# A change to a kernel

A Trainium2 kernel in Tile for eight cores. Each change is traced through the code before it is run; then its result is given, and at the end why.

## The inputs

From the reference program:

~~~python
kernel_name = 'mk_sandwich_d2_jaxref_r8_917bb6'
~~~

The reference program's inputs, by name, type and shape, before any split over the cores:

~~~text
L0_attn_x: bfloat16 [2, 1024, 256]
L0_attn_wq_codes: bfloat16 [256, 2048]
L0_attn_wq_scales: bfloat16 [8, 2048]
L0_attn_bq: bfloat16 [2048]
L0_attn_wk_codes: bfloat16 [256, 2048]
L0_attn_wk_scales: bfloat16 [8, 2048]
L0_attn_bk: bfloat16 [2048]
L0_attn_wv_codes: bfloat16 [256, 2048]
L0_attn_wv_scales: bfloat16 [8, 2048]
L0_attn_bv: bfloat16 [2048]
L0_attn_wo_codes: bfloat16 [2048, 256]
L0_attn_wo_scales: bfloat16 [64, 256]
L0_attn_bo: bfloat16 [256]
L0_ffn_gate_w: bfloat16 [704, 256]
L0_ffn_up_w: bfloat16 [704, 256]
L0_ffn_down_w: bfloat16 [256, 704]
L0_ffn_gate_s: bfloat16 [704]
L0_ffn_up_s: bfloat16 [704]
L0_ffn_down_s: bfloat16 [256]
L1_attn_w_attn: bfloat16 [256, 768]
L1_attn_b_attn: bfloat16 [768]
L1_attn_w_proj: bfloat16 [256, 256]
L1_attn_b_proj: bfloat16 [256]
L1_ffn_gate_w: bfloat16 [16, 256]
L1_ffn_Wg: bfloat16 [16, 256, 128]
L1_ffn_Wu: bfloat16 [16, 256, 128]
L1_ffn_Wd: bfloat16 [16, 128, 256]
L1_ffn_sWg: bfloat16 [256, 256]
L1_ffn_sWu: bfloat16 [256, 256]
L1_ffn_sWd: bfloat16 [256, 256]
~~~

## The kernel

This version passes the check below. Parts that the changes do not touch are left out, as marked.

~~~python
import math
from concourse import mybir
import concourse.bass as bass
AF = mybir.ActivationFunctionType
OP = mybir.AluOpType
BF = mybir.dt.bfloat16
F32 = mybir.dt.float32
I32 = mybir.dt.int32
ALL = ("core_a", "core_b", "hbm")
G8 = [list(range(8))]
EPS = 1e-5
def input_shard_spec():
    return {
        "L0_attn_wq_codes": (None, ALL), "L0_attn_wq_scales": (None, ALL), "L0_attn_bq": (ALL,),
        "L0_attn_wk_codes": (None, ALL), "L0_attn_wk_scales": (None, ALL), "L0_attn_bk": (ALL,),
        "L0_attn_wv_codes": (None, ALL), "L0_attn_wv_scales": (None, ALL), "L0_attn_bv": (ALL,),
    }
class Model:
    TICK, PHASE = 3413.0, 1580.0
    def __init__(self):
        self.free = {"PE": 0.0, "ACT": 0.0, "DVE": 0.0, "POOL": 0.0}
        self.writes, self.reads, self.born = {}, {}, {}
        self.columns = {}
        self.last_end = 0.0
        self.count = 0
        self.silu = False
    def span(self, ap):
        dims = list(ap.ap)
        row = dims[0][0] or 1
        lo = ap.offset % row if row > 1 else ap.offset
        return ap.tensor.name, lo, lo + 1 + sum((n - 1) * st for (st, n) in dims[1:])
    def access(self, table, ap):
        name, lo, hi = self.span(ap)
        return max([0.0] + [t for (a, b, t) in table.get(name, ()) if a < hi and lo < b])
    def note(self, table, ap, t):
        name, lo, hi = self.span(ap)
        lst = table.setdefault(name, [])
        lst[:] = [(a, b, u) for (a, b, u) in lst if not (lo <= a and b <= hi)]
        lst.append((lo, hi, t))
    def idle_at(self, name):
        return max([self.born.get(name, 0.0)] + [t for tb in (self.writes, self.reads) for (_, _, t) in tb.get(name, ())])
    def column_time(self, t):
        k = int((t - self.PHASE) // self.TICK)
        if self.columns.get(k - 1, 0) < 2600:
            return 0.8333
        return 0.4167 if self.columns.get(k - 2, 0) < 2600 else 0.5128
# ... lines 47 to 79 left out
        print("OP", eng, op, int(start), int(end - start), outs[0].tensor.name)
# ... lines 81 to 87 left out
    def __init__(self, eng, model, real):
        self._e, self._m, self._r = eng, model, real
# ... lines 90 to 106 left out
def kernel(tc, ins, outs):
    nc = tc.nc
    M = Model()
    V, S, T, P = (Engine(e, M, r) for (e, r) in (("DVE", nc.vector), ("ACT", nc.scalar), ("PE", nc.tensor), ("POOL", nc.gpsimd)))
    SY = nc.sync
    x = ins["L0_attn_x"]
    out = outs[0]
    with tc.sbuf_pool(name="cst", bufs=1) as cst, tc.sbuf_pool(name="wk", bufs=2) as wk, \
            tc.sbuf_pool(name="sm", bufs=2) as sm, tc.psum_pool(name="ps", bufs=2) as ps:
        held = {"S": [], "W": [], "B": []}
        BUFS = {"S": 2, "W": 2, "B": 1}
# ... lines 118 to 121 left out
        def free_at(tag):
            if len(held[tag]) < BUFS[tag]:
                return 0.0
            if held[tag][0] in opened:
                return 1e9
            return max([M.idle_at(held[tag][0])] + [max(M.access(M.writes, f[1]), M.free["DVE"]) + (1300 if f[2] == 1.03 else 600) for f in pend if f[0] == held[tag][0]])
        def defer(bank, ap, fn, prio=1.05, item=None):
            pend.append((bank, ap, prio, fn, item or cur[0]))
        def issue(f):
            pend.remove(f)
            was, cur[0] = cur[0], f[4]
            before, M.last_end = M.last_end, 0.0
            f[3]()
            ended[f[4]] = max(ended.get(f[4], 0.0), M.last_end)
            cur[0], M.last_end = was, max(before, M.last_end)
        def flush(match=lambda f: True):
            while any(match(f) for f in pend):
                issue(next(f for f in pend if match(f)))
        def flush_mine():
            flush(lambda f: f[4] == cur[0])
        def bank_of(tag, shape, dt):
            if len(held[tag]) == BUFS[tag]:
                assert held[tag][0] not in opened
                flush(lambda f: f[0] == held[tag][0])
            t = ps.tile(shape, dt, name="ps" + tag, tag=tag, bufs=BUFS[tag])
            M.born[t.tensor.name] = free_at(tag)
            held[tag].append(t.tensor.name)
            if len(held[tag]) > BUFS[tag]:
                held[tag].pop(0)
            return t
        def psS(dt=F32, w=1024):
            return bank_of("S", [128, w], dt)
        def psW(shape, dt=F32):
            return bank_of("W", shape, dt)
        bankA = ps.tile([128, 256], F32, name="psA", tag="A", bufs=1)
        def psA(shape, dt=F32):
            v = bankA[0:shape[0], 0:256]
            if dt != F32:
                v = v.bitcast(dt)
            v = v[:, 0:math.prod(shape[1:])]
            if len(shape) == 3:
                v = v.rearrange("p (a b) -> p a b", a=shape[1])
            elif len(shape) == 4:
                v = v.rearrange("p (a b c) -> p a b c", a=shape[1], b=shape[2])
            return v
        def psB(shape, dt=F32):
            return bank_of("B", shape, dt)
        turn = [0, True]
        def psF(shape, dt=F32):
            turn[0] += 1
            return psB(shape, dt) if turn[1] and turn[0] % 3 == 0 else psW(shape, dt)
        identb = cst.tile([128, 128], BF, name="identb")
        identf = cst.tile([128, 128], F32, name="identf")
        maskb = cst.tile([128, 128], BF, name="maskb")
        onesr = cst.tile([1, 128], BF, name="onesr")
        ones = cst.tile([128, 1], BF, name="ones")
        cTs = [cst.tile([128, 128], BF, name=f"cT{b}") for b in range(2)]
        nhalf = cst.tile([128, 8], F32, name="nhalf")
# ... lines 180 to 188 left out
        xb = [cst.tile([128, 8, 256], BF, name=f"xb{b}") for b in range(2)]
# ... lines 190 to 193 left out
        def load_w(m):
            wc[m] = cst.tile([128, 2, 256], BF, name=f"wc{m}")
            scl[m] = cst.tile([128, 256], BF, name=f"scl{m}")
            SY.dma_start(out=wc[m][:], in_=ins[f"L0_attn_w{m}_codes"][:, :].rearrange("(p n) f -> p n f", p=128))
            SY.dma_start(out=scl[m][:], in_=ins[f"L0_attn_w{m}_scales"][:, :].unsqueeze(1).to_broadcast([8, 16, 256]))
        load_w("k")
        load_w("q")
        bqk = cst.tile([128, 3, 2], BF, name="bqk")
# ... lines 202 to 208 left out
        bqkf = cst.tile([128, 3, 2], F32, name="bqkf")
        warm = psW([128, 512])
        wsrc = cst.tile([128, 512], BF, name="wsrc")
# ... lines 212 to 214 left out
        gT = cst.tile([128, 2, 704], BF, name="gT")
        uT = cst.tile([128, 2, 704], BF, name="uT")
        dT = cst.tile([128, 6, 256], BF, name="dT")
# ... lines 218 to 223 left out
        rgT = cst.tile([128, 2, 16], BF, name="rgT")
        SY.dma_start_transpose(out=rgT[:], in_=ins["L1_ffn_gate_w"][:, :])
        dsb = cst.tile([128, 256], BF, name="dsb")
        gub = wk.tile([128, 2, 704], BF, name="gub", tag="OR", bufs=2)
# ... lines 228 to 230 left out
        woc = cst.tile([128, 16, 256], BF, name="woc")
        wos = [wk.tile([128, 8, 256], BF, name="wos", tag="R8", bufs=2) for _ in range(2)]
# ... lines 233 to 237 left out
        bor = cst.tile([1, 256], BF, name="bor")
        SY.dma_start(out=bor[:], in_=ins["L0_attn_bo"][:].unsqueeze(0))
        pid = SY.partition_id()
        xo = [cst.tile([128, 256], BF, name=f"xo{b}") for b in range(2)]
        for b in range(2):
            SY.dma_start(out=xo[b][:], in_=x[b, bass.ds(pid * 128, 128), :])
        wa = cst.tile([128, 2, 3, 32], BF, name="wa")
# ... lines 245 to 248 left out
        ba = cst.tile([64, 2], BF, name="ba")
# ... lines 250 to 253 left out
        bvl = cst.tile([128, 32], BF, name="bvl")
        SY.dma_start(out=bvl[:], in_=bav[2, bass.ds(pid * 32, 32)].partition_broadcast(128))
        wp = cst.tile([128, 2, 256], BF, name="wp")
        SY.dma_start(out=wp[:], in_=ins["L1_attn_w_proj"][:, :].rearrange("(n p) f -> p n f", p=128))
        bpr = cst.tile([1, 256], BF, name="bpr")
        SY.dma_start(out=bpr[:], in_=ins["L1_attn_b_proj"][:].unsqueeze(0))
        Wg = cst.tile([128, 18, 2, 128], BF, name="Wg")
        Wu = cst.tile([128, 18, 2, 128], BF, name="Wu")
        Wd = cst.tile([128, 18, 256], BF, name="Wd")
        w = wc
        wo = woc
        waq = cst.tile([128, 2, 2, 64], BF, name="waq")
        kz = cst.tile([128, 1024], BF, name="kz")
        baf = cst.tile([64, 2], F32, name="baf")
        rgTf = cst.tile([128, 2, 16], F32, name="rgTf")
        def wprep(m):
            V.tensor_tensor(w[m][:], wc[m][:], scl[m][:].unsqueeze(1).to_broadcast([128, 2, 256]), OP.mult)
        def prep_wo():
            for i in range(0, 16, 2):
                V.tensor_tensor(wo[:, i:i + 2, :], woc[:, i:i + 2, :], wos[i // 8][:, i % 8:i % 8 + 2, :], OP.mult)
                yield 0, 500, 450
        def prep_rest():
            for (W, i) in ((gT, 0), (uT, 1)):
                for c in range(2):
                    P.tensor_tensor(W[:, c, :], W[:, c, :], gub[:, i, :], OP.mult)
                    yield 1700
            P.tensor_scalar(dsb[:], dsb[:], 0.5, None, OP.mult)
            yield 300
            for i in range(6):
                P.tensor_tensor(dT[:, i, :], dT[:, i, :], dsb[:], OP.mult)
                yield 625
        def load_moe():
# ... lines 286 to 300 left out
        def prep_l1():
            qz[0] = wk.tile([128, 2, 1024], BF, name="qz", tag="xT")
# ... lines 303 to 314 left out
        rl = cst.tile([128, 64], F32, name="rl")
        rl0 = rl[:, 0:32].rearrange("p (b h q) -> p b h q", b=2, h=2)
        rl1 = rl[:, 32:64].rearrange("p (b q h) -> p b q h", b=2, h=2)
        def rstd_of(mv, n):
            ve = sm.tile([128, n], F32, name="ve", tag=f"ve{n}", bufs=4)
            V.tensor_scalar(ve[:], mv[:, :, 1], EPS, None, OP.add)
            rs = sm.tile([128, n], F32, name="rs", tag=f"rs{n}", bufs=8)
            P.tensor_tensor(rs[:], ve[:], nhalf[:, 0:n], OP.pow)
            return rs
        def ln_stats(src):
            st = sm.tile([128, 6], F32, name="st", bufs=4)
            V.bn_stats(st[:], src)
            mv = sm.tile([128, 1, 2], F32, name="mv", bufs=8)
            V.bn_aggr(mv[:, 0, :], st[:])
            return mv, rstd_of(mv, 1)
        def ln_apply(dst, src, mv, rs):
            V.tensor_scalar(dst, src, mv[:, 0, 0:1], rs[:, 0:1], OP.subtract, OP.mult)
        def a2a(dst, src, pat, stream, kind, parts=((0, 128),)):
            with tc.collective(replica_groups=G8, shared_outs=[dst], sems=len(parts), stream=stream) as cc:
                incs = [cc.remote_dma_broadcast_einops(dst[p0:p1], src[p0:p1], remote_sem=sem, **{kind: pat}) for (sem, (p0, p1)) in zip(cc.sems, parts)]
                for (sem, inc, (p0, p1)) in zip(cc.sems, incs, parts):
                    cc.wait_inc(sem, inc, acquire=[dst[p0:p1]])
            t = max(M.access(M.writes, src) + 100, M.free["POOL"]) + 600 + dst.free_size() * dst.partition_size() * 2 / 360.0 + 1000
            M.free["POOL"] = max(M.free["POOL"], M.access(M.writes, src) + 150)
            M.note(M.writes, dst, t)
            M.last_end = max(M.last_end, t)
        qT, kT, vA, xTs = {}, {}, {}, {}
        def l0_ln(b):
            early = b == 0
            xn = xb[b]
            st = sm.tile([128, 8, 6], F32, name="st8", bufs=2)
            mv = sm.tile([128, 8, 2], F32, name="mv8", bufs=2)
            nm = sm.tile([128, 8], F32, name="nm8", bufs=2)
            xT = wk.tile([128, 2, 1024], BF, name="xT")
            xTs[b] = xT
            rs = [None, None]
            def stats(hf):
                for i in range(hf * 4, hf * 4 + 4):
                    V.bn_stats(st[:, i, :], xb[b][:, i, :])
                for i in range(hf * 4, hf * 4 + 4):
                    V.bn_aggr(mv[:, i, :], st[:, i, :])
                rs[hf] = rstd_of(mv[:, hf * 4:hf * 4 + 4, :], 4)
            def norm(hf):
                r = rs[hf]
                if early:
                    V.scalar_tensor_tensor(nm[:, hf * 4:hf * 4 + 4], mv[:, hf * 4:hf * 4 + 4, 0], -1.0, r[:], OP.mult, OP.mult)
                for i in range(4):
                    ii = hf * 4 + i
                    if early and i >= 2:
                        S.activation(out=xn[:, ii, :], in_=xb[b][:, ii, :], func=AF.Identity,
                                     scale=r[:, i:i + 1], bias=nm[:, ii:ii + 1])
                    else:
                        V.tensor_scalar(xn[:, ii, :], xb[b][:, ii, :], mv[:, ii, 0:1], r[:, i:i + 1], OP.subtract, OP.mult)
            def trans(hf):
                pt = psF([128, 2, 512], BF)
                for i in range(4):
                    for c in range(2):
                        T.transpose(pt[:, c, i * 128:i * 128 + 128], xn[:, hf * 4 + i, :].rearrange("p (d n) -> p n d", n=2)[:, c, :], identb[:])
                if early:
                    S.copy(xT[:, 0, hf * 512:hf * 512 + 512], pt[:, 0, :])
                    V.tensor_copy(xT[:, 1, hf * 512:hf * 512 + 512], pt[:, 1, :])
                else:
                    V.tensor_copy(xT[:, :, hf * 512:hf * 512 + 512], pt[:])
            qT[b] = wk.tile([128, 2, 1024], BF, name="qT")
            kT[b] = wk.tile([128, 2, 1024], BF, name="kT")
            vA[b] = wk.tile([128, 8, 2, 130], BF, name="vA")
            if early:
                S.copy(bqkf[:], nhalf[:, 0:6].rearrange("p (a b) -> p a b", a=3))
                stats(0)
                stats(1)
                norm(0)
                wprep("k")
                wprep("q")
                trans(0)
                P.memset(vA[b][:, :, :, 128:129], 1.0)
                P.tensor_copy(bqkf[:], bqk[:])
                P.memset(kz[64:128, :], 0.0)
                norm(1)
                for _ in l0_qk(0, 0, [("k", 0), ("q", 0)], act=(("q", 0),)):
                    flush()
                trans(1)
            else:
                P.memset(vA[b][:, :, :, 128:129], 1.0)
                for hf in range(2):
                    for i in range(hf * 4, hf * 4 + 4):
                        V.bn_stats(st[:, i, :], xb[b][:, i, :])
                        V.bn_aggr(mv[:, i, :], st[:, i, :])
                        yield 0, 300, "now"
                    rs[hf] = rstd_of(mv[:, hf * 4:hf * 4 + 4, :], 4)
                    yield 0, 500, 200
                    for i in range(4):
                        ii = hf * 4 + i
                        (V if hf else P).tensor_scalar(xn[:, ii, :], xb[b][:, ii, :], mv[:, ii, 0:1], rs[hf][:, i:i + 1],
                                                       OP.subtract, OP.mult)
                        if hf:
                            yield 0, 300, "now"
                    if hf == 0:
                        yield 0, 0, "now"
                yield 0, 0
                trans(0)
                yield 450, 2500, 650
                trans(1)
                yield 450, 800, 650
        def l0_qk(b, h, todo, act=()):
            for (m, hf) in todo:
                dst, j = (kT[b], 1) if m == "k" else (qT[b], 0)
                pm = psF([128, 512])
                for c in range(2):
                    T.matmul(pm[:], w[m][:, c, h * 128:h * 128 + 128], xTs[b][:, c, hf * 512:hf * 512 + 512],
                             start=c == 0, stop=c == 1)
                def evac(m=m, hf=hf, dst=dst, j=j, pm=pm):
                    if (m, hf) in act or (act and M.free["ACT"] + 300 < M.free["DVE"]):
                        S.activation(out=dst[:, h, hf * 512:hf * 512 + 512], in_=pm[:], func=AF.Identity,
                                     bias=bqkf[:, j, h:h + 1])
                    else:
                        V.tensor_scalar(dst[:, h, hf * 512:hf * 512 + 512], pm[:], bqkf[:, j, h:h + 1], None, OP.add)
                defer(pm.tensor.name, pm[:], evac, 1.02)
                yield 430, 300, 0 if (m, hf) in act else 700
        def l0_v(b):
            for i2 in range(4):
                pm = psF([128, 2, 256])
                for i in range(2):
                    for c in range(2):
                        T.matmul(pm[:, i, :], xTs[b][:, c, (i2 * 2 + i) * 128:(i2 * 2 + i) * 128 + 128], w["v"][:, c, :],
                                 start=c == 0, stop=c == 1)
                def evac(i2=i2, pm=pm):
                    copy = S.copy if M.free["ACT"] + 200 < M.free["DVE"] else V.tensor_copy
                    copy(vA[b][:, i2 * 2:i2 * 2 + 2, :, 0:128], pm[:].rearrange("p i (h d) -> p i h d", h=2))
                defer(pm.tensor.name, pm[:], evac, 1.04)
                yield 430, 300, 700
        OT, OR, Pts = {}, {}, {}
        SC0 = 1.0 / math.sqrt(128.0)
        def l0_s(b, h, j):
            Pts[b, h, j] = wk.tile([128, 8, 512], BF, name="Pt", tag="Pt", bufs=5)
            for kk in range(4):
                s = psS()
                for i in range(2):
                    kt = kk * 2 + i
                    T.matmul(s[:, i * 512:i * 512 + 512], kT[b][:, h, kt * 128:kt * 128 + 128],
                             qT[b][:, h, j * 512:j * 512 + 512], start=True, stop=True)
                S.activation(out=Pts[b, h, j][:, kk * 2:kk * 2 + 2, :].rearrange("p a q -> p (a q)"), in_=s[:], func=AF.Exp, scale=SC0)
                yield 427, 904
        def l0_pv(b, h, j):
            if (h, j) == (0, 0):
                OT[b] = [wk.tile([128, 8, 128], BF, name=f"OT{hh}", bufs=1) for hh in range(2)]
            Pt = Pts[b, h, j]
            for q2 in range(2):
                bank = psF([128, 512])
                pa = bank[:, 0:260].rearrange("p (i d) -> p i d", i=2)
                pt = bank[:, 384:512].bitcast(BF).rearrange("p (i d) -> p i d", i=2)
                q0 = j * 4 + q2 * 2
                for i in range(2):
                    for kt in range(8):
                        T.matmul(pa[:, i, 0:129], Pt[:, kt, (q2 * 2 + i) * 128:(q2 * 2 + i) * 128 + 128], vA[b][:, kt, h, 0:129],
                                 start=kt == 0, stop=kt == 7)
                    if i == 0:
                        yield 500, 0, "now"
                def norm(pa=pa, pt=pt, q0=q0, bank=bank):
                    V.reciprocal(rl0[:, b, h, q0:q0 + 2], pa[:, :, 128])
                    on = sm.tile([128, 2, 128], BF, name="on", bufs=4)
                    if M.free["ACT"] + 300 < M.free["DVE"]:
                        for i in range(2):
                            S.activation(out=on[:, i, :], in_=pa[:, i, 0:128], func=AF.Copy, scale=rl0[:, b, h, q0 + i:q0 + i + 1])
                    else:
                        V.tensor_tensor(on[:], pa[:, :, 0:128],
                                        rl0[:, b, h, q0:q0 + 2].unsqueeze(2).to_broadcast([128, 2, 128]), OP.mult)
                    def fin():
                        for i in range(2):
                            T.transpose(pt[:, i, :], on[:, i, :], identb[:])
                        if M.free["ACT"] + 300 < M.free["DVE"]:
                            S.activation(out=OT[b][h][:, q0:q0 + 2, :], in_=pt, func=AF.Identity, bias=bqkf[:, 2, h:h + 1])
                        else:
                            V.tensor_scalar(OT[b][h][:, q0:q0 + 2, :], pt, bqkf[:, 2, h:h + 1], None, OP.add)
                    defer(bank.tensor.name, on[:], fin, 1.05, ("fin", b, h))
                defer(bank.tensor.name, pa, norm, 1.03)
                yield 1010, 800 * q2, 620
        def l0_send(b, h):
            flush(lambda f: f[4] == ("fin", b, h))
            OR[b, h] = wk.tile([128, 8, 128], BF, name="OR", tag="OR", bufs=2)
            a2a(OR[b, h][:], OT[b][h][:], "R p S f -> S p R f", f"o{h}", "rearrange")
            yield 112, 2300
        x2, hR = {}, {}
        def res_ln(a, xin, dst):
            mv, rs = ln_stats(a)
            yield 0, 1600
            z = sm.tile([128, 256], F32, name="z", bufs=3)
            V.scalar_tensor_tensor(z[:], a, rs[:, 0:1], xin, OP.mult, OP.add)
            mv2, rs2 = ln_stats(z[:])
            yield 0, 2000
            ln_apply(dst, z[:], mv2, rs2)
            yield 0, 500
            return z, mv, rs
        def res_fix(xo_, z, mv, rs):
            mr = sm.tile([128, 1], F32, name="mr", bufs=4)
            V.tensor_tensor(mr[:], mv[:, 0, 0:1], rs[:, 0:1], OP.mult)
            V.tensor_scalar(xo_, z[:], mr[:, 0:1], None, OP.subtract)
        def l0_post(b):
            while (b, 1) not in OR:
                yield 0, 300
            pa = psA([128, 256])
            T.matmul(pa[:], onesr[:], bor[:], start=True, stop=False)
            for hd in range(2):
                if hd == 1:
                    yield 0, max(0, M.access(M.writes, OR[b, 1][:]) - M.free["PE"])
                for r in range(8):
                    T.matmul(pa[:], OR[b, hd][:, r, :], wo[:, 2 * r + hd, :], start=False, stop=hd == 1 and r == 7)
                yield 860, 150
            h = sm.tile([128, 256], BF, name="h")
            z, mv, rs = yield from res_ln(pa[:], xo[b][:], h[:])
            while "rest" not in done:
                yield 0, 300
            pt = psA([128, 2, 128], BF)
            for c in range(2):
                T.transpose(pt[:, c, :], h[:, c * 128:c * 128 + 128], identb[:])
            hT = sm.tile([128, 2, 128], BF, name="hT")
            V.tensor_copy(hT[:], pt[:])
            x1 = sm.tile([128, 256], F32, name="x1")
            yield 110, 450
            hh = sm.tile([128, 6, 128], BF, name="hh")
            for g3 in range(2):
                gu = psS()
                pg = gu[:, 0:384].rearrange("p (i t) -> p i t", i=3)
                pu = gu[:, 512:896].rearrange("p (i t) -> p i t", i=3)
                for (pp, W) in ((pg, gT), (pu, uT)):
                    for i in range(3):
                        it = g3 * 3 + i
                        i0 = it * 128 if it < 5 else 576
                        for c in range(2):
                            T.matmul(pp[:, i, :], W[:, c, i0:i0 + 128], hT[:, c, :], start=c == 0, stop=c == 1)
                th = sm.tile([128, 3, 128], BF, name="th", tag="thm", bufs=4)
                S.activation(out=th[:], in_=pg, func=AF.Tanh, scale=0.5)
                if g3 == 0:
                    res_fix(x1[:], z, mv, rs)
                a = sm.tile([128, 3, 128], BF, name="a", tag="am", bufs=4)
                V.scalar_tensor_tensor(a[:], th[:], 1.0, pg, OP.add, OP.mult)
                V.tensor_tensor(hh[:, g3 * 3:g3 * 3 + 3, :], pu, a[:], OP.mult)
                yield 670, 1300 if g3 else -1, 1000, 760
            pa = psA([128, 256])
            for it in range(6):
                lo = 0 if it < 5 else 64
                T.matmul(pa[:], hh[lo:128, it, :], dT[lo:128, it, :], start=it == 0, stop=it == 5)
            yield 640, 150
            h = sm.tile([128, 256], BF, name="h")
            z, mv, rs = yield from res_ln(pa[:], x1[:], h[:])
            pt = psA([128, 2, 128], BF)
            for c in range(2):
                T.transpose(pt[:, c, :], h[:, c * 128:c * 128 + 128], identb[:])
            hT = sm.tile([128, 2, 128], BF, name="hTs")
            V.tensor_copy(hT[:], pt[:])
            x2[b] = wk.tile([128, 256], F32, name="x2")
            hR[b] = wk.tile([128, 8, 256], BF, name="hR", tag="R8", bufs=2)
            a2a(hR[b][:], hT[:].rearrange("p c t -> p (c t)"), "R p f -> S p R f", "h", "repeat")
            res_fix(x2[b][:], z, mv, rs)
            yield 110, 3300
        yR, q1, k1, v1, P1 = {}, {}, {}, {}, {}
        def l1_qkv(b, hf):
            if hf == 0:
                q1[b] = qz[0]
                k1[b] = kz
                v1[b] = wk.tile([128, 8, 2, 18], BF, name="v1")
                P.memset(v1[b][:, :, :, 16:17], 1.0)
            q, k, v = q1[b], k1[b], v1[b]
            hv = hR[b][:].rearrange("p r (c t) -> p r c t", c=2)
            for (dst, j) in ((k, 1), (q, 0)):
                pm = psF([64, 512])
                for c in range(2):
                    T.matmul(pm[:], waq[:, c, j, :], hv[:, hf * 4:hf * 4 + 4, c, :], start=c == 0, stop=c == 1)
                cols = slice(hf * 512, hf * 512 + 512)
                def evac(j=j, pm=pm, cols=cols):
                    if j == 0:
                        for h in range(2):
                            rows = slice(32 * h, 32 * h + 32)
                            S.activation(out=q[rows, h, cols], in_=pm[rows, :], func=AF.Identity, bias=baf[rows, 0:1])
                    else:
                        V.tensor_scalar(k[0:64, cols], pm[:], baf[:, 1:2], None, OP.add)
                defer(pm.tensor.name, pm[:], evac, 1.02)
                yield 430, 300, 0 if j == 0 else 700
            pv = psF([128, 4, 32])
            for r in range(4):
                for c in range(2):
                    T.matmul(pv[:, r, :], hv[:, hf * 4 + r, c, :], wa[:, c, 2, :], start=c == 0, stop=c == 1)
            defer(pv.tensor.name, pv[:], lambda: V.tensor_tensor(
                v[:, hf * 4:hf * 4 + 4, :, 0:16], pv[:].rearrange("p r (h d) -> p r h d", h=2),
                bvl[:].rearrange("p (h d) -> p h d", h=2).unsqueeze(1).to_broadcast([128, 4, 2, 16]), OP.add), 1.04)
            yield 250, 250
        def l1_s(b, j):
            P1[b, j] = [wk.tile([128, 4, 2, 512], BF, name="P1", tag="Pt", bufs=5) for _ in range(j + 1)]
            for kt in range(4 * j + 4):
                q0 = max(0, kt * 128 - j * 512)
                wd = 512 - q0
                diag = kt >= 4 * j
                s = psS()
                for h in range(2):
                    if diag:
                        T.matmul(s[:, h * 512:h * 512 + 128], identb[:], maskb[:], start=True, stop=False)
                cuts = [(0, 128, False), (128, wd, True)] if diag else [(0, wd, True)]
                for (a0, a1, st) in cuts:
                    if a0 < a1:
                        for h in range(2):
                            T.matmul(s[:, h * 512 + a0:h * 512 + a1], k1[b][:, kt * 128:kt * 128 + 128],
                                     q1[b][:, h, j * 512 + q0 + a0:j * 512 + q0 + a1], start=st, stop=True)
                S.activation(out=P1[b, j][kt // 4][:, kt % 4, :, q0:512], in_=s[:].rearrange("p (h q) -> p h q", h=2)[:, :, 0:wd],
                             func=AF.Exp, scale=0.25)
                steps[b, j] = kt + 1
                yield 100 + wd * 0.5, 70 + wd * 1.67
        yS, steps = {}, {}
        def l1_pv(b, j):
            if j == 0:
                yS[b] = wk.tile([128, 8, 2, 16], BF, name="y")
            pa = (psA if b else psW)([128, 4, 2, 18])
            if not b:
                opened.add(pa.tensor.name)
            for q in range(4):
                qt = 4 * j + q
                while steps.get((b, j), 0) <= qt:
                    yield 0, 250
                yield 0, max(0, M.access(M.writes, P1[b, j][qt // 4][:, qt % 4, :, :]) - M.free["PE"])
                for h in range(2):
                    for kt in range(qt + 1):
                        T.matmul(pa[:, q, h, 0:17], P1[b, j][kt // 4][:, kt % 4, h, q * 128:q * 128 + 128], v1[b][:, kt, h, 0:17],
                                 start=kt == 0, stop=kt == qt)
            yield 0, 0
            if not b:
                opened.remove(pa.tensor.name)
            V.reciprocal(rl1[:, b, 4 * j:4 * j + 4, :], pa[:, :, :, 16])
            V.tensor_tensor(yS[b][:, 4 * j:4 * j + 4, :, :], pa[:, :, :, 0:16],
                            rl1[:, b, 4 * j:4 * j + 4, :].unsqueeze(3).to_broadcast([128, 4, 2, 16]), OP.mult)
            if j == 1:
                yR[b] = wk.tile([128, 8, 32], BF, name="yR")
                a2a(yR[b][:], yS[b][:].rearrange("p s h d -> p s (h d)"), "R p S f -> S p R f", "y", "rearrange")
            yield 0, 0
        def l1_post(b):
            last = b == 1
            turn[1] = False
            bank = psA if last else psB
            pt = bank([128, 2, 128], BF)
            yv = yR[b][:].rearrange("p r f -> p (r f)")
            for c in range(2):
                T.transpose(pt[:, c, :], yv[:, c * 128:c * 128 + 128], identb[:])
            yT = sm.tile([128, 2, 128], BF, name="yT")
            V.tensor_copy(yT[:], pt[:])
            yield 110, 350
            pa = bank([128, 256])
            T.matmul(pa[:], onesr[:], bpr[:], start=True, stop=False)
            for c in range(2):
                T.matmul(pa[:], yT[:, c, :], wp[:, c, :], start=False, stop=c == 1)
            x3 = sm.tile([128, 256], F32, name="x3")
            h = sm.tile([128, 256], F32, name="hf", bufs=1)
            yield 220, 150
            z, mv, rs = yield from res_ln(pa[:], x2[b][:], h[:])
            pt = bank([128, 2, 128])
            for c in range(2):
                T.transpose(pt[:, c, :], h[:, c * 128:c * 128 + 128], identf[:])
            hT = sm.tile([128, 2, 128], BF, name="hTm")
            hTf = sm.tile([128, 2, 128], F32, name="hTf")
            V.tensor_copy(hTf[:], pt[:])
            V.tensor_copy(hT[:], pt[:])
            yield 500, 450
            while "silu" not in done:
                yield 0, 300
            hh = sm.tile([128, 18, 128], BF, name="hm", bufs=2)
            cB = sm.tile([128, 16, 128], BF, name="cB", bufs=1)
            made = set()
            prio = 0.55 if last else 1.55
            def part(what, e0, ap):
                made.add((what, e0))
                if ("h", e0) in made and ("c", e0) in made:
                    def weigh():
                        V.tensor_tensor(hh[:, e0:e0 + 4, :], hh[:, e0:e0 + 4, :], cB[:, e0:e0 + 4, :], OP.mult)
                        made.add(("w", e0))
                    defer(None, ap, weigh, prio)
            def upto(key):
                while key not in made:
                    issue(next(f for f in pend if f[4] == cur[0]))
            def group(e0):
                n = 2 if e0 == 16 else 4
                direct = last and e0 >= 8
                if direct and e0 == 16 and "tail0" in routed:
                    gu, off = psB([128, 512]), 256
                else:
                    gu, off = psS(), 512
                pg = gu[:, 0:n * 128].rearrange("p (e t) -> p e t", e=n)
                pu = gu[:, off:off + n * 128].rearrange("p (e t) -> p e t", e=n)
                if direct and e0 < 16:
                    upto(("c", e0))
                for (pp, W) in ((pg, Wg), (pu, Wu)):
                    for i in range(n):
                        for c in range(2):
                            T.matmul(pp[:, i, :], W[:, e0 + i, c, :], hT[:, c, :], start=c == 0, stop=c == 1)
                    if W is Wg and not last:
                        opened.add(gu.tensor.name)
                        yield 450, 0, "now"
                        opened.remove(gu.tensor.name)
                a = sm.tile([128, 4, 128], BF, name="am", bufs=4)[:, 0:n, :]
                uc = sm.tile([128, 4, 128], BF, name="thm", bufs=4)[:, 0:n, :]
                hs = hh[:, e0:e0 + n, :]
                def prod():
                    V.tensor_tensor(hs, uc, a, OP.mult)
                    if direct or e0 == 16:
                        made.add(("w", e0))
                    else:
                        part("h", e0, hs)
                def copies():
                    S.copy(uc, pu)
                    defer(None, uc, prod, prio)
                def prod16():
                    V.tensor_tensor(hs, pu, a, OP.mult)
                    made.add(("w", e0))
                def silu():
                    S.activation(out=a, in_=pg, func=AF.Silu)
                    if not direct:
                        defer(gu.tensor.name, pu, copies, prio)
                    elif e0 == 16:
                        defer(gu.tensor.name, a, prod16, prio)
                    else:
                        defer(gu.tensor.name, pu, weighed, prio)
                def weighed():
                    V.tensor_tensor(uc, pu, cB[:, e0:e0 + 4, :], OP.mult)
                    defer(None, a, prod, prio)
                defer(gu.tensor.name, pg, silu, prio)
            pr = bank([128, 16])
            for c in range(2):
                T.matmul(pr[:], hTf[:, c, :], rgTf[:, c, :], start=c == 0, stop=c == 1)
            routed.add(b)
            sg = sm.tile([128, 16], F32, name="sg")
            S.activation(out=sg[:], in_=pr[:], func=AF.Tanh, scale=0.5)
            V.tensor_scalar(sg[:], sg[:], 1.0, 0.5, OP.add, OP.mult)
            m8 = sm.tile([128, 8], F32, name="m8")
            V.max(m8[:], sg[:])
            rp = sm.tile([128, 16], F32, name="rp")
            V.match_replace(rp[:], m8[:], sg[:], 0.0)
            ck = sm.tile([128, 16], F32, name="ck")
            V.tensor_tensor(ck[:], sg[:], rp[:], OP.subtract)
            den = sm.tile([128, 1], F32, name="den")
            V.tensor_reduce(den[:], m8[:], mybir.AxisListType.X, OP.add)
            V.tensor_scalar(den[:], den[:], 1e-6, None, OP.add)
            rd = sm.tile([128, 1], F32, name="rd")
            V.reciprocal(rd[:], den[:])
            cb = sm.tile([128, 16], F32, name="cb")
            V.tensor_scalar(cb[:], ck[:], rd[:, 0:1], 2.5, OP.mult, OP.mult)
            yield 30, -1, 0
            yield from group(0)
            res_fix(x3[:], z, mv, rs)
            yield 1100, -1
            def bcast(e4):
                pc = psW([128, 4, 128])
                for i in range(4):
                    T.matmul(pc[:, i, :], identb[:, e4 * 4 + i:e4 * 4 + i + 1].to_broadcast([128, 128]), cT[:], start=True, stop=True)
                cs = cB[:, e4 * 4:e4 * 4 + 4, :]
                def evac():
                    (S.copy if e4 % 2 or not last else V.tensor_copy)(cs, pc[:])
                    part("c", e4 * 4, cs)
                defer(pc.tensor.name, pc[:], evac, prio - 0.01)
# ... lines 768 to 795 left out
            if not last:
                opened.add(pa.tensor.name)
            for (j, e0) in enumerate((0, 4, 16, 8, 12)):
                while ("w", e0) not in made:
                    yield 0, 100
                n = 2 if e0 == 16 else 4
                yield 0, max(0, M.access(M.writes, hh[:, e0:e0 + n, :]) - M.free["PE"] - 60)
                for e in range(e0, e0 + n):
                    T.matmul(pa[:], hh[:, e, :], Wd[:, e, :], start=e == 0, stop=e == 15)
                yield 500, 0, "now"
            if not last:
                opened.remove(pa.tensor.name)
            yield 0, 0
            mv, rs = ln_stats(pa[:])
            u = sm.tile([128, 256], F32, name="t", bufs=1)
            V.tensor_scalar(u[:], pa[:], mv[:, 0, 0:1], None, OP.subtract)
            if not last:
                routed.add("tail0")
            yield 0, 1500
            xf = wk.tile([128, 256], BF, name="xf")
            V.scalar_tensor_tensor(xf[:], u[:], rs[:, 0:1], x3[:], OP.mult, OP.add)
            xR = wk.tile([128, 8, 256], BF, name="xR", tag="R8", bufs=2)
            ov = out[b, :, :].rearrange("(r p) f -> p r f", p=128)
# ... lines 819 to 822 left out
            if last:
                routed.add("end")
            yield 0, 0
        safe = cst.tile([1, 1], I32, name="safe")
        SAFE_LO, SAFE_HI = 1e-26, 1e13
        def guard():
            t1 = sm.tile([128, 64], F32, name="t1", bufs=1)
            V.tensor_scalar(t1[:], rl[:], SAFE_LO, None, OP.is_ge)
            yield 0, 0
            t2 = sm.tile([128, 64], F32, name="t2", bufs=1)
            V.scalar_tensor_tensor(t2[:], rl[:], SAFE_HI, t1[:], OP.is_le, OP.mult)
            yield 0, 0
            t3 = sm.tile([128, 1], F32, name="t3", bufs=1)
            V.tensor_reduce(t3[:], t2[:], mybir.AxisListType.X, OP.min)
            t4 = sm.tile([128, 1], BF, name="t4", bufs=1)
# ... lines 838 to 841 left out
            t5 = sm.tile([1, 1], F32, name="t5", bufs=1)
            yield 0, 0
            V.tensor_copy(t5[:], pc[:])
            t8 = sm.tile([1, 8, 1], F32, name="t8", bufs=1)
            a2a(t8[:], t5[:], "R p f -> S p R f", "f", "repeat", ((0, 1),))
            yield 30, 2500
            t6 = sm.tile([1, 1], F32, name="t6", bufs=1)
            V.tensor_reduce(t6[:], t8[:].rearrange("p r f -> p (r f)"), mybir.AxisListType.X, OP.add)
            V.tensor_copy(safe[:], t6[:])
            yield 0, 0
        def safe_rows(s, n, scale, vals, width, kts, dst):
            mx = sm.tile([128, 1], F32, name="mx", bufs=2)
            V.tensor_reduce(mx[:], s[:, 0:n], mybir.AxisListType.X, OP.max)
            nb = sm.tile([128, 1], F32, name="nb", bufs=2)
            V.tensor_scalar(nb[:], mx[:], -scale, None, OP.mult)
            p = wk.tile([128, 1024], BF, name="psafe", tag="Pt", bufs=5)
            S.activation(out=p[:, 0:n], in_=s[:, 0:n], func=AF.Exp, scale=scale, bias=nb[:, 0:1])
# ... lines 859 to 861 left out
            pT = wk.tile([128, 8, 128], BF, name="pTsafe", tag="Pt", bufs=5)
# ... lines 863 to 866 left out
            r = sm.tile([128, 1], F32, name="rsafe", bufs=2)
            V.reciprocal(r[:], pa[:, width:width + 1])
            V.tensor_scalar(dst, pa[:, 0:width], r[:, 0:1], None, OP.mult)
        def safe_l0(b):
            xT = xTs[b] = wk.tile([128, 2, 1024], BF, name="xT")
# ... lines 872 to 877 left out
            qT[b] = wk.tile([128, 2, 1024], BF, name="qT")
            kT[b] = wk.tile([128, 2, 1024], BF, name="kT")
            vA[b] = wk.tile([128, 8, 2, 130], BF, name="vA")
            P.memset(vA[b][:, :, :, 128:129], 1.0)
            OT[b] = [wk.tile([128, 8, 128], BF, name=f"OT{hh}", bufs=1) for hh in range(2)]
            run(l0_v(b))
            for h in range(2):
                run(l0_qk(b, h, KQ))
                for qt in range(8):
# ... lines 887 to 890 left out
                    on = sm.tile([128, 128], BF, name="on1", bufs=2)
                    safe_rows(s, 1024, SC0, lambda kt: vA[b][:, kt, h, 0:129], 128, 8, on[:])
                    pt = psW([128, 128], BF)
                    T.transpose(pt[:], on[:], identb[:])
                    V.tensor_scalar(OT[b][h][:, qt, :], pt[:], bqkf[:, 2, h:h + 1], None, OP.add)
                run(l0_send(b, h))
        def safe_l1(b):
            if b == 0:
                qz[0] = wk.tile([128, 2, 1024], BF, name="qz", tag="xT")
# ... lines 900 to 902 left out
            y = wk.tile([128, 8, 2, 16], BF, name="y")
# ... lines 904 to 913 left out
            yR[b] = wk.tile([128, 8, 32], BF, name="yR")
            a2a(yR[b][:], y[:].rearrange("p s h d -> p s (h d)"), "R p S f -> S p R f", "y", "rearrange")
        def run(pieces):
            for _ in pieces:
                flush()
            flush()
        routed = set()
        def silu_table():
            d = sm.tile([128, 1], F32, name="dsilu")
            S.activation(out=d[:], in_=nhalf[:, 0:1], func=AF.Silu)
            yield 0, 0
        E = mybir.EngineType
        KQ = [("k", 0), ("q", 0), ("k", 1), ("q", 1)]
        AQ = (None,)
        SLOW = 1.23
# ... lines 929 to 980 left out
        def warm_up(until):
            n = 256 * M.column_time(M.free["PE"])
            if M.free["PE"] + n >= until:
                return
            for tag in ("W", "S"):
                if not any(f[0] in held[tag] for f in pend) and not opened & set(held[tag]) and all(M.idle_at(nm) <= M.free["PE"] + 250 for nm in held[tag]):
                    d = psW([128, 256])[:] if tag == "W" else psS(w=1024)[:, 0:256]
                    break
            else:
                return
            while M.free["PE"] + 256 * M.column_time(M.free["PE"]) < until:
                T.matmul(d, identb[:], wsrc[:, 0:256], start=True, stop=True)
# ... lines 993 to 1105 left out
~~~

## The check

Each version is built for the chip and then run in the instruction-level simulator with its race detector on. The run must end, and the outputs must be finite and agree with the reference within bounds. A version can fail by a data race, a semaphore race, a deadlock, NaN or inf, wrong values, a read of memory that it has not written, or a refusal by the build. The simulator fills memory that was never written with NaN and refuses most reads of bytes that still belong to an earlier tile. Tile gives a tile its slot at its first write; tiles of one tag take their slots in the order in which the code first writes them, while other ready work may be reordered; a deadlock over slots is found when the kernel is built.

## Change 1, to the kernel above

~~~diff
--- before.py
+++ after.py
@@ -543,11 +543,13 @@
                             T.matmul(pp[:, i, :], W[:, c, i0:i0 + 128], hT[:, c, :], start=c == 0, stop=c == 1)
                 th = sm.tile([128, 3, 128], BF, name="th", tag="thm", bufs=4)
                 S.activation(out=th[:], in_=pg, func=AF.Tanh, scale=0.5)
-                if g3 == 0:
-                    res_fix(x1[:], z, mv, rs)
+                up = sm.tile([128, 3, 128], BF, name="up", tag="thm", bufs=4)
+                S.copy(up[:], pu)
                 a = sm.tile([128, 3, 128], BF, name="a", tag="am", bufs=4)
                 V.scalar_tensor_tensor(a[:], th[:], 1.0, pg, OP.add, OP.mult)
-                V.tensor_tensor(hh[:, g3 * 3:g3 * 3 + 3, :], pu, a[:], OP.mult)
+                V.tensor_tensor(hh[:, g3 * 3:g3 * 3 + 3, :], up[:], a[:], OP.mult)
+                if g3 == 1:
+                    res_fix(x1[:], z, mv, rs)
                 yield 670, 1300 if g3 else -1, 1000, 760
             pa = psA([128, 256])
             for it in range(6):
~~~

### Trace

1. The diff has three parts.
 - Hunk a removes `if g3 == 0: res_fix(x1[:], z, mv, rs)` from its place after the Tanh. It touches x1, z, mv, rs and the tag mr (bufs 4).
 - Hunk b adds `up`, a [128, 3, 128] BF tile with tag "thm" and bufs=4, and `S.copy(up[:], pu)`, an ACT read of PSUM tag S. The second product now reads `up[:]` instead of `pu`.
 - Hunk c adds `if g3 == 1: res_fix(...)` after the product.

2. Operands of the copy. `pu = gu[:, 512:896].rearrange("p (i t) -> p i t", i=3)` has shape [128, 3, 128] in F32, and `up` is [128, 3, 128] in BF. ScalarE may read PSUM and write bf16 to SBUF. The same kernel does `S.copy(uc, pu)` with a bf16 `uc`. The columns 512 to 895 are bytes 2048 to 3583, wholly in the second bank of the 4 KiB tile. The matmuls for both `pg` and `pu` are issued before it in the loop `for (pp, W) in ((pg, gT), (pu, uT))`, so every byte read is written. This closes.

3. Operands of the product. `V.tensor_tensor(hh[:, g3*3:g3*3+3, :], up[:], a[:], OP.mult)` has two SBUF inputs, both starting at partition 0, so they share a quadrant. The Trainium skill (VectorE page) ties the hang to two SBUF inputs in different quadrants, so that does not arise. Both inputs are bf16 and the output is bf16.

4. Does tag "thm" run out of slots? Its bufs is 4. Per g3 trip the first writes are th (Tanh on ACT), then up (copy on ACT). Over the two trips: th0 slot 0, up0 slot 1, th1 slot 2, up1 slot 3. For b=1 the slots come round again: th needs th0 of b=0 released by its `scalar_tensor_tensor`, and up needs up0 released by its product. Both readers are issued within the same trip, before any later first write. No read of an old tile is issued after a new allocation that needs its slot.

5. Interleaving with `group`, which uses `uc` on tag "thm" and `a` on tag "am". There the tile() call precedes a deferred write, and the slot comes at the first write. `uc` is written by `copies` or `weighed`, and read by the deferred `prod`. Up to how many `uc` can be written and unread when l0_post of b=1 writes th and up? With `last` false, the deferred copies are followed by `defer(None, uc, prod, prio)`. A pending `prod` holds a slot whose read is not yet in program order. If all four thm slots are held like this when a new thm tile is first written, the new one would wait on a release that comes later in the code.

6. Can l0_post(1) run beside l1_post(0)'s groups? `group` needs `while "silu" not in done`, and the Silu function belongs to a table switch placed by `silu_table`. l0_post uses Tanh and l0 uses Exp. The schedule lines 929 to 980 and 993 to 1105 are left out, but the name "silu" suggests the switch follows the last Exp, which is in l1_s(1). l1_s(1) needs hR[1], which l0_post(1) sends at its end. On that reading l0_post(1) is over before any `uc` is written, and the interleaving does not occur. Both l0_post instances could overlap with each other, but each trip consumes its own tiles without a yield in between. Closed as far as the printed lines go.

7. Space. Tag "thm" already has 4 slots of 4·128·2 = 1024 bytes, from `uc`; `up` needs 768. The slot maximum is unchanged, so SBUF growth is zero.

8. PSUM waits. The old reader of `pu` was the DVE product; now ACT reads `pu` while DVE reads `pg`. `pg` lies in columns 0 to 383, bank one, and `pu` in bank two. Is there a bank conflict between the ACT copy and the DVE read? The banks differ. Release of `gu` depends on all accessors, so the next psS first write that takes its slot waits for both ACT reads and the DVE read.

9. Moving res_fix: does anything read x1 before g3 == 1 ends? The reader is `res_ln(pa[:], x1[:], h[:])`, after the loop and after the dT matmuls. The write at g3 == 1 precedes it in program order. The condition fires exactly once, as range(2) includes 1.

10. Are z, mv, rs still alive one trip later? z has bufs=3, mv bufs=8, rs bufs=8 on "rs1". Between the trips stands one yield, `yield 670, -1, ...`. Other generators may allocate there: l0_ln(1) uses "rs4" and "mv8", which are distinct. Another l0_post or l1_post calling res_ln would allocate one z and two each of mv and rs. Exceeding z's 3 takes three new z first writes in that yield; at most two posts run, each with long phases. mv needs eight, that is, four res_ln calls. The original already held z across earlier yields, and the later `x2` use holds its own.

11. The values: bf16 rounding of `pu` before the product is new. hh is bf16 anyway, and the MoE path rounds `uc` likewise, so the relative error of about 2^-9 adds little. The Trainium skill gives ScalarE fp32 internal computation; a copy is exact apart from the final cast.

12. Engine model effects: the copy raises M.free["ACT"], which may flip choices such as `M.free["ACT"] + 300 < M.free["DVE"]`. Either branch computes the same values, though a changed order of pieces could meet an assertion such as `assert held[tag][0] not in opened`; the lines that pick pieces are left out, and free_at returns 1e9 for an opened bank.

13. Weighing: no certain fault was found. The riskiest new access is the longer hold of z and mv across one yield, closed by bufs=3 and bufs=8; the slot order on "thm" is closed by the same-trip reads. The forecast is a pass, with residual risk in the shifted schedule.

Verdict before the run: it passes the check (chance of passing: 85 in 100).

### Result

The version passed the check.

## Why change 1 passed

A near version was refused by the build:

~~~text
AssertionError: tensor_tensor: in0 and in1 cannot both be in PSUM; an instruction reads at most one non-scalar input from PSUM (copy one to SBUF first)
~~~

From that version to this one:

~~~diff
--- before.py
+++ after.py
@@ -544,7 +544,9 @@
                 th = sm.tile([128, 3, 128], BF, name="th", tag="thm", bufs=4)
                 S.activation(out=th[:], in_=pg, func=AF.Tanh, scale=0.5)
+                up = sm.tile([128, 3, 128], BF, name="up", tag="thm", bufs=4)
+                S.copy(up[:], pu)
                 a = sm.tile([128, 3, 128], BF, name="a", tag="am", bufs=4)
-                V.tensor_tensor(a[:], pg, pu, OP.mult)
-                V.scalar_tensor_tensor(hh[:, g3 * 3:g3 * 3 + 3, :], th[:], 1.0, a[:], OP.add, OP.mult)
+                V.scalar_tensor_tensor(a[:], th[:], 1.0, pg, OP.add, OP.mult)
+                V.tensor_tensor(hh[:, g3 * 3:g3 * 3 + 3, :], up[:], a[:], OP.mult)
                 if g3 == 1:
                     res_fix(x1[:], z, mv, rs)
~~~

The deciding rule is that a VectorE instruction takes at most one tensor input from PSUM. The message states it, and the Trainium skill (PSUM page) states it too, adding that the chip reads a second PSUM input as zeros without an error.

`pg` and `pu` are both slices of `gu = psS()`, so both lie in PSUM. The place that could most easily break is therefore where gate and up products meet. In this version they never meet in PSUM. `V.scalar_tensor_tensor(a[:], th[:], 1.0, pg, OP.add, OP.mult)` takes `th` from SBUF and only `pg` from PSUM. `S.copy(up[:], pu)` brings `pu` into SBUF on ScalarE, and `V.tensor_tensor(..., up[:], a[:], OP.mult)` then has two SBUF inputs.

The near version wrote `V.tensor_tensor(a[:], pg, pu, OP.mult)`, which is the pair the message describes: `in0` is `pg` and `in1` is `pu`. The lines that differ remove that pair.

The rest holds as well. `up` fits the existing "thm" slots, and each trip reads its own `th` and `up` before yielding. The moved `res_fix(x1[:], z, mv, rs)` still precedes `res_ln(pa[:], x1[:], h[:])` in the code. The simulator pass settles nothing about the chip; no chip run is shown.

The trace in hindsight. The forecast was right. Steps 2 and 3 decided it: ScalarE may read `pu`, and the new product has two SBUF inputs. The trace used this only for quadrants; it never named the rule of one PSUM input, nor counted the PSUM inputs of `V.scalar_tensor_tensor`, which has one, `pg`.

Step 11 is false in "relative error of about 2^-9" as a bound: bf16 stores 7 fraction bits, so rounding reaches 2^-8. The values still passed.

Step 6 rested on the name "silu" and on left-out schedule lines. Step 10's "at most two posts run" was a guess, and step 12 left the choice of pieces open. The result settles these doubts for the schedule that was built and run. Step 10 also leaves out, in "four res_ln calls", that `l1_post` makes one more `ln_stats` call outside `res_ln`.

To carry over. When an elementwise product on VectorE is regrouped around matmul results, list the memory of each tensor input and check that at most one is in PSUM. A factor first copied to SBUF by ScalarE no longer counts.
